# A change to a kernel

A Trainium2 kernel in raw Bass. Each change is traced through the code before it is run; then its result is given, and at the end why.

## The inputs

From the reference program:

~~~python
kernel_name = 'mk_adaln_d1_jaxref_r8_2bd802'
~~~

The reference program's inputs, by name, type and shape:

~~~text
L0_attn_x: float32 [8, 512, 128]
L0_attn_Wqkv: float32 [384, 128]
L0_attn_bqkv: float32 [384]
L0_attn_Wout: float32 [128, 128]
L0_attn_bout: float32 [128]
L0_attn_gamma: float32 [128]
L0_attn_beta: float32 [128]
L0_ffn_ln1_w: float32 [128]
L0_ffn_ln1_b: float32 [128]
L0_ffn_w_qkv: float32 [128, 384]
L0_ffn_w_proj: float32 [128, 128]
L0_ffn_ln2_w: float32 [128]
L0_ffn_ln2_b: float32 [128]
L0_ffn_gate_w: float32 [128, 8]
L0_ffn_gate_b: float32 [8]
L0_ffn_w1: float32 [8, 128, 512]
L0_ffn_w2: float32 [8, 512, 128]
L0_c: float32 [8, 128]
L0_wmod: float32 [128, 768]
~~~

## The kernel

This version passes the check below. Parts that the changes do not touch are left out, as marked.

~~~python
import concourse.bass as bass
from concourse import mybir
from contextlib import ExitStack
F32 = mybir.dt.float32
BF16 = mybir.dt.bfloat16
I32 = mybir.dt.int32
U32 = mybir.dt.uint32
ALU = mybir.AluOpType
ACT = mybir.ActivationFunctionType
AX = mybir.AxisListType.X
P = 128
B = 8
L = 512
D = 128
H = 16
E = D // H
C = L // P
T = B * C
NE = 8
HID = 4 * D
HC = HID // P
MT = T + NE - 1
G = 4
GH = H // G
VW = 32
S = H // 2
KR = 6 * E
LN_EPS = 1e-5
FEAT_EPS = 1e-4
NM = 6
Q_PART = (0, 0, 0, 1, 1, 2)
K_PART = (0, 1, 2, 0, 1, 0)
LIN_HALF = [(p // GH) % 2 for p in range(H)]
LIN_SLOT = [GH * (p // (2 * GH)) + p % GH for p in range(H)]
SOFT_HALF = [(p % GH) // 2 for p in range(H)]
SOFT_SLOT = [2 * (p // GH) + p % 2 for p in range(H)]
C_ID = 0
C_CAUSAL = C_ID + P
C_HMASK = C_CAUSAL + P
# ... lines 40 to 50 stand in the diff
                 ln2_w, ln2_b, gate_w, gate_b, w1, w2, c_in, wmod, consts, out):
    k = Buffers()
    (k.x, k.wqkv, k.bqkv, k.wout, k.bout, k.gamma, k.beta,
     k.ln1_w, k.ln1_b, k.w_qkv, k.w_proj, k.ln2_w, k.ln2_b,
     k.gate_w, k.gate_b, k.w1, k.w2, k.c_in, k.wmod, k.consts, k.out) = (
        x, wqkv, bqkv, wout, bout, gamma, beta, ln1_w, ln1_b, w_qkv, w_proj, ln2_w, ln2_b,
        gate_w, gate_b, w1, w2, c_in, wmod, consts, out)
    top = ExitStack()
    with top:
        def sb(name, shape, dt=F32, ctx=top):
            return ctx.enter_context(nc.sbuf_tensor(name, shape, dt))
        k.bank = [top.enter_context(nc.psum_tensor(f"bank{i}", [P, 4 * P], F32)) for i in range(4)]
        k.pair = [top.enter_context(nc.psum_tensor(f"pair{i}", [P, 8 * P], F32)) for i in range(2)]
        k.bank += [k.pair[0][:, 0:512], k.pair[0][:, 512:1024], k.pair[1][:, 0:512], k.pair[1][:, 512:1024]]
        k.x_all = sb("x_all", [P, T * D])
        k.v_all = sb("v_all", [P, T * D])
        k.fq_all = sb("fq_all", [P, B * L])
        k.h_all = sb("h_all", [P, T * D])
        k.qs = [sb(f"q_stack{i}", [P, S, L], BF16) for i in range(2)]
        k.ks = [sb(f"k_stack{i}", [P, 2, S, L], BF16) for i in range(2)]
        k.vp = [sb(f"values{i}", [P, C, H, E + 1]) for i in range(2)]
        k.s_stk = [top.enter_context(nc.semaphore(f"stacks{i}")) for i in range(2)]
        k.mod4 = sb("mod4", [P, 4 * B * D])
        k.gb_all = sb("gb_all", [P, B * D])
        k.G_OF, k.B_OF, k.CB_OF, k.SB_OF = 0, B * D, 2 * B * D, 3 * B * D
        k.cst = sb("cst", [P, C_ALL])
        k.ident = k.cst[:, C_ID:C_ID + P]
        k.causal = k.cst[:, C_CAUSAL:C_CAUSAL + P]
        k.hmask = k.cst[:, C_HMASK:C_HMASK + H]
        k.wlt = sb("wlt", [P, 3 * D])
        k.woutt = sb("woutt", [P, D])
        k.wsm = sb("wsm", [P, 3 * D])
        k.wproj = sb("wproj", [P, D])
        k.gatew = sb("gatew", [P, NE])
        k.bq2 = sb("bq2", [P, 4])
        k.lnw = sb("lnw", [P, 4])
        k.ca1t = sb("ca1t", [P, B])
        k.sat = sb("sat", [P, B])
        k.rows = sb("rows", [P, 2 * D])
        k.BV, k.BO = k.rows[:, 0:D], k.rows[:, D:2 * D]
        k.gateb = sb("gateb", [P, 1])
        k.spare = sb("spare", [P, U4 + 1])
        k.halfneg = sb("halfneg", [P, C])
        def tiles(ap, n):
            return ap.rearrange("p (c d) -> p c d", c=n)
        def rep(ap, n):
            return ap.unsqueeze(1).to_broadcast([P, n, ap.shape[1]])
        k.parts_dram = nc.dram_tensor("bf16_parts", [B, 6, P, L], BF16).ap()
        k.mod_dram = nc.dram_tensor("modulation", [5, B, D], F32).ap()
        k.rows_dram = nc.dram_tensor("token_rows", [T * P, 3 * D], F32).ap()
        k.tiles, k.rep = tiles, rep
        setup_phase(nc, k)
        linear_prepare(nc, k)
        linear_attend(nc, k)
        softmax_prepare(nc, k)
        with ExitStack() as late:
            k.w1_all = sb("experts_w1", [P, NE * HID], ctx=late)
            k.w2_all = sb("experts_w2", [P, NE * HID], ctx=late)
            k.s_w = late.enter_context(nc.semaphore("experts_weights_in"))
            softmax_attend(nc, k)
            route_phase(nc, k)
def setup_phase(nc, k):
    with ExitStack() as ctx:
        def sb(name, shape, dt=F32):
            return ctx.enter_context(nc.sbuf_tensor(name, shape, dt))
        def sem(name):
            return ctx.enter_context(nc.semaphore(name))
        wl_raw = sb("wl_raw", [P, 3, D])
        wo_raw = sb("wo_raw", [P, D])
        wo_pos = sb("wo_pos", [P, D])
        bv_raw = sb("bv_raw", [P, D])
        ws_raw = sb("ws_raw", [P, 3 * D])
        c_raw = sb("c_raw", [B, D])
        c_exp = sb("c_exp", [B, D])
        c_rec = sb("c_rec", [B, D])
        c_silu = sb("c_silu", [B, D])
        ct = sb("ct", [P, B])
        wm = sb("wm", [P, NM * D])
        gamma_r = sb("gamma_r", [B, D])
        beta_r = sb("beta_r", [B, D])
# ... lines 131 to 162 left out
        with nc.Block() as block:
            @block.sync
            def _(sp):
                for dst, src in ((c_raw[:], k.c_in), (k.cst[:], k.consts), (wm[:], k.wmod)):
# ... lines 167 to 216 left out
            def _(dve):
                step = [0]
                def done(ins):
                    step[0] += 1
                    ins.then_inc(s_v, 1)
                def after():
                    dve.wait_ge(s_v, step[0])
# ... lines 224 to 226 left out
                done(dve.tensor_scalar(c_exp[:], c_exp[:], 1.0, None, ALU.add))
                after()
                done(dve.reciprocal(c_rec[:], c_exp[:]))
                after()
                done(dve.tensor_tensor(c_silu[:], c_raw[:], c_rec[:], ALU.mult))
# ... lines 232 to 237 left out
                done(dve.tensor_scalar(k.ca1t[:], k.bank[2][:, B:2 * B], 1.0, None, ALU.add))
# ... lines 239 to 249 left out
                done(dve.tensor_scalar(sgn[:], gates, 0.0, 2.0, ALU.is_ge, ALU.mult))
                after()
                done(dve.tensor_scalar(sgn[:], sgn[:], -1.0, None, ALU.add))
                after()
                done(dve.tensor_tensor(mag[:], gates, sgn[:], ALU.mult))
                after()
                done(dve.tensor_scalar(mag[:], mag[:], 0.25, None, ALU.max))
                after()
                dve.tensor_tensor(mrow[:, 4, :], mag[:, 1], sgn[:, 1], ALU.mult).then_inc(s_mr, 1)
                done(dve.tensor_tensor(mag[:, 0], mag[:, 0], sgn[:, 0], ALU.mult))
                after()
                dve.tensor_tensor(mrow[:, 0, :], mag[:, 0], gamma_r[:], ALU.mult).then_inc(s_mr, 1)
                dve.tensor_tensor(mrow[:, 1, :], mag[:, 0], beta_r[:], ALU.mult).then_inc(s_mr, 1)
# ... lines 263 to 271 left out
                done(dve.tensor_scalar(k.bq2[:, 2:4], k.bq2[:, 0:2], FEAT_EPS, None, ALU.add))
# ... lines 273 to 275 left out
                after()
# ... lines 277 to 325 left out
def norm_stats(dve, k, st, mv, ve, src, s_st, s_mv, s_ve, rounds, steps=range(STAT_STEPS)):
# ... lines 327 to 329 left out
    for u in steps:
# ... lines 331 to 338 left out
        if u >= 2:
            dve.wait_ge(s_mv, rounds * N + (u - 1) * C)
            dve.tensor_scalar(ve[:, (u - 2) * C:(u - 1) * C], mv[:, (u - 2) * C:(u - 1) * C, 1], LN_EPS, None,
                              ALU.add).then_inc(s_ve, 1)
# ... lines 343 to 345 left out
def linear_prepare(nc, k):
    N = U4 * C
    with ExitStack() as ctx:
        def sb(name, shape, dt=F32):
            return ctx.enter_context(nc.sbuf_tensor(name, shape, dt))
# ... lines 351 to 369 left out
        with nc.Block() as block:
# ... lines 371 to 386 left out
            def _(dve):
# ... lines 388 to 390 left out
                def normalise(it):
                    for i in range(N):
# ... lines 393 to 396 left out
                        dve.tensor_scalar(xn[:, i * D:(i + 1) * D], k.x_all[:, (it * N + i) * D:(it * N + i + 1) * D],
                                          mv[:, i, 0:1], rs[:, i:i + 1], ALU.subtract, ALU.mult).then_inc(s_xn, 1)
                def feature(it, u, z):
                    return k.fq_all[:, (it * U4 + u) * L:(it * U4 + u + 1) * L] if z == 0 else fk[:, u, :]
                def features(it, u):
                    for z in range(2):
# ... lines 403 to 407 left out
                        dve.tensor_scalar(feature(it, u, z), k.bank[4 + 2 * (u % 2) + z][:], k.bq2[:, 2 + z:3 + z],
                                          FEAT_EPS, ALU.add, ALU.max).then_inc(s_rl, 1)
                    for z in range(2):
                        dve.wait_ge(s_rl, it * 2 * U4 + 2 * u + z + 1)
                        dve.scalar_tensor_tensor(feature(it, u, z), ex[:, u % 2, z, :], 1.0, feature(it, u, z),
                                                 ALU.min, ALU.add).then_inc(s_ph, 1)
                def rests(it, u):
                    for z in range(2):
# ... lines 416 to 419 left out
                        dve.tensor_tensor(r1[:, z, :], feature(it, u, z), part(parts, u, z, 0),
                                          ALU.subtract).then_inc(s_r1, 1)
                def values(it):
                    for u in range(U4):
                        dve.wait_ge(s_v, it * U4 + u + 1)
                        cols = slice((it * U4 + u) * C * D, (it * U4 + u + 1) * C * D)
                        dve.tensor_tensor(k.tiles(k.v_all[:, cols], C), k.tiles(k.bank[u][:], C), k.rep(k.BV, C),
                                          ALU.add).then_inc(s_vc, 1)
# ... lines 428 to 444 left out
            def _(pool):
                def last_part(it, u):
                    for z in range(2):
                        pool.wait_ge(s_p2, it * 2 * U4 + 2 * u + z + 1)
                        pool.tensor_tensor(part(parts, u, z, 2), r1[:, z, :], part(parts, u, z, 1),
                                           ALU.subtract).then_inc(s_p3, 1)
# ... lines 451 to 533 left out
def linear_attend(nc, k):
    with ExitStack() as ctx:
        def sb(name, shape, dt=F32):
            return ctx.enter_context(nc.sbuf_tensor(name, shape, dt))
# ... lines 538 to 560 left out
        with nc.Block() as block:
# ... lines 562 to 659 left out
            def _(dve):
                def masked(b, n):
                    wait(dve, s_at, b * NU + n + 1)
                    wait(dve, s_nm, b * NU + n - R4 + 1)
                    dve.tensor_tensor(am[:, n % R4, :, :], k.tiles(b_at[n % 2][:], GH), k.rep(k.causal, GH),
                                      ALU.mult).then_inc(s_am, 1)
                def state(b, u, c):
                    wait(dve, s_sm, b * (C - 1) + c + 1)
                    dve.tensor_tensor(spad[u][:, c, :].rearrange("p (h w) -> p h w", h=H)[:, :, 0:E + 1],
                                      b_state[:, 0:H * (E + 1)].rearrange("p (h w) -> p h w", h=H),
                                      k.hmask.unsqueeze(2).to_broadcast([P, H, E + 1]),
                                      ALU.mult).then_inc(s_sp, 1)
                def normalise(q, c):
                    wait(dve, s_tr, q + 1)
                    heads = b_tr[:].rearrange("p (h w) -> p h w", h=H)
                    dve.tensor_scalar(den[:, c % 2, :], heads[:, :, E], EPS, None, ALU.add).then_inc(s_de, 1)
# ... lines 676 to 678 left out
                    dve.tensor_tensor(on[:, c % 2, :].rearrange("p (h e) -> p h e", h=H), heads[:, :, 0:E],
                                      den[:, c % 2, :].unsqueeze(2).to_broadcast([P, H, E]),
                                      ALU.mult).then_inc(s_on, 1)
                def output(b):
                    wait(dve, s_y, b * C + C)
                    dve.tensor_tensor(k.tiles(k.v_all[:, bass.ds(b * (C * D), C * D)], C), k.tiles(b_y[:], C),
                                      k.rep(k.BO, C), ALU.add).then_inc(s_yc, 1)
# ... lines 686 to 710 left out
            def _(act):
                def values(b, u):
                    wait(act, s_nm, (b - 1) * NU)
                    act.activation(vp[u][:, :, :, 0:E], k.v_all[:, bass.ds(b * (C * D), C * D)]
# ... lines 715 to 735 left out
def softmax_prepare(nc, k):
    N = U4 * C
    with ExitStack() as ctx:
        def sb(name, shape, dt=F32):
            return ctx.enter_context(nc.sbuf_tensor(name, shape, dt))
# ... lines 741 to 757 left out
        with nc.Block() as block:
# ... lines 759 to 774 left out
            def _(dve):
                LAYERS = ((k.v_all, k.x_all, k.G_OF), (k.x_all, k.h_all, k.CB_OF))
# ... lines 777 to 781 left out
                def scaled(it, m):
                    src, _, gain = LAYERS[m]
                    norm_stats(dve, k, st, mv[:, m], ve, lambda i: tile(src, it, i), s_st, s_mv, s_ve, it * 3 + m)
                    for i in range(N):
                        dve.scalar_tensor_tensor(tmp[:, i * D:(i + 1) * D], tile(src, it, i), mv[:, m, i, 0:1],
                                                 row(it, i, gain), ALU.subtract, ALU.mult).then_inc(s_t1, 1)
                def shifted(it, m):
                    dst = LAYERS[m][1]
                    for i in range(N):
# ... lines 791 to 795 left out
                        dve.scalar_tensor_tensor(tile(dst, it, i), tmp[:, i * D:(i + 1) * D], rs[:, m, i:i + 1],
                                                 tile(k.x_all, it, i) if m == 0 else row(it, i, k.SB_OF),
                                                 ALU.mult, ALU.add).then_inc(s_ln, 1)
                    dve.wait_ge(s_ln, (it * 2 + m + 1) * N)
                def normalised(it):
                    norm_stats(dve, k, st, mv[:, 2], ve, lambda i: tile(k.h_all, it, i), s_st, s_mv, s_ve, it * 3 + 2)
                    for i in range(N):
# ... lines 803 to 806 left out
                        dve.tensor_scalar(xn[:, i * D:(i + 1) * D], tile(k.h_all, it, i),
                                          mv[:, 2, i, 0:1], rs[:, 2, i:i + 1], ALU.subtract, ALU.mult).then_inc(s_xn, 1)
                def rests(it, u):
                    for z in range(2):
# ... lines 811 to 813 left out
                        dve.tensor_tensor(r1[:, z, :], k.bank[4 + 2 * (u % 2) + z][:], part(parts, u, z, 0),
                                          ALU.subtract).then_inc(s_r1, 1)
# ... lines 816 to 830 left out
            def _(pool):
                def first(it):
                    for u in range(U4):
                        b = it * U4 + u
                        xu = k.tiles(k.x_all[:, b * C * D:(b + 1) * C * D], C)
                        pool.tensor_tensor(xu, xu, k.rep(k.mod4[:, k.B_OF + b * D:k.B_OF + (b + 1) * D], C),
                                           ALU.add).then_inc(s_z, 1)
                        rstd(pool, k, rs[:, 0], ve, u, s_ve, s_rs, it * 3)
                first(0)
                for it in range(ROUNDS):
# ... lines 841 to 845 left out
                    for n in range(2 * U4):
                        u, z = n // 2, n % 2
                        pool.wait_ge(s_p2, it * 2 * U4 + n + 1)
                        pool.tensor_tensor(part(parts, u, z, 2), r1[:, z, :], part(parts, u, z, 1),
                                           ALU.subtract).then_inc(s_p3, 1)
            @block.scalar
            def _(act):
                act.sem_inc(s_vc, 1)
                with act.Fori(0, B // U4) as it:
# ... lines 855 to 858 left out
                    for u in range(U4):
# ... lines 860 to 870 left out
                        act.activation(k.v_all[:, bass.ds(it * (N * D) + u * C * D, C * D)], k.bank[u][:],
# ... lines 872 to 894 left out
def softmax_attend(nc, k):
    with ExitStack() as ctx:
        def sb(name, shape, dt=F32):
            return ctx.enter_context(nc.sbuf_tensor(name, shape, dt))
# ... lines 899 to 919 left out
        with nc.Block() as block:
# ... lines 921 to 949 left out
            def _(pool):
                def body(it, first, last):
                    for u in range(2):
                        b = it * 2 + u
                        wait(pool, s_pv, (b - 1) * (G * C))
                        for c in range(C):
                            pool.tensor_copy(vp[u][:, c, :, 0:E],
                                             k.v_all[:, bass.ds(b * (C * D) + c * D, D)].rearrange("p (h e) -> p h e", h=H)
# ... lines 958 to 1048 left out
            def _(dve):
                def maximum(i, n, x):
# ... lines 1051 to 1053 left out
                    dve.reduce_max(mx[:, i % 2, col:col + 1], b_m[x % 2][:], AX).then_inc(s_mr, 1)
                def normalise(i, n):
# ... lines 1056 to 1060 left out
                    dve.tensor_tensor(on[:, c % 2, :].rearrange("p (h e) -> p h e", h=H), heads[:, :, 0:E],
                                      den[:, c % 2, :].unsqueeze(2).to_broadcast([P, H, E]), ALU.mult).then_inc(s_fo, 1)
                def add(i, n):
# ... lines 1064 to 1066 left out
                    dve.tensor_tensor(y, y, b_misc[:, 0:P], ALU.add).then_inc(s_fh, 1)
                def body(it, first, last):
                    for i in range(NG):
# ... lines 1070 to 1072 left out
                        for kt in range(C):
# ... lines 1074 to 1076 left out
                            if kt == 0 and not (first and i <= G):
                                add(i - 1, n - 1)
# ... lines 1079 to 1088 left out
                add(NG - 1, B * G - 1)
                for c in range(C):
                    normalise(c, B * G + c)
                    add(c, B * G + c)
# ... lines 1093 to 1126 left out
def route_phase(nc, k):
    with ExitStack() as ctx:
        def sb(name, shape, dt=F32):
            return ctx.enter_context(nc.sbuf_tensor(name, shape, dt))
        k.logits_t = k.v_all[0:NE, :]
        k.token_u = sb("e_token_u", [P, MT], U32)
        k.fetch_u = sb("e_fetch_u", [P, MT], U32)
        k.expert_i = sb("e_expert_i", [P, MT], I32)
# ... lines 1135 to 1140 left out
def gate(nc, k):
    N = U4 * C
    with ExitStack() as ctx:
        def sb(name, shape, dt=F32):
            return ctx.enter_context(nc.sbuf_tensor(name, shape, dt))
# ... lines 1146 to 1156 left out
        s_tr, s_ht = sem("e_transposed"), sem("e_transposed_out")
        s_gr = sem("e_gates_stored")
        s_gl, s_lt = sem("e_gate_products"), sem("e_logits_out")
        with nc.Block() as block:
            @block.sync
            def _(sp):
                for u in range(U4):
                    sp.sem_inc(s_cp[u], 16)
                for b in range(B):
                    sp.dma_start(token_rows(k, b * C, C, 1), k.rep(k.gb_all[:, b * D:(b + 1) * D], C)).then_inc(s_gr, 16)
                with sp.Fori(0, B // U4) as it:
                    for u in range(U4):
                        sp.wait_ge(s_xn, it * N + (u + 1) * C)
                        sp.dma_start(token_rows(k, it * N + u * C, C, 0),
                                     k.tiles(xn[:, u * C * D:(u + 1) * C * D], C)).then_inc(s_cp[u], 16)
                for u in range(U4):
                    sp.wait_ge(s_cp[u], 16 * (B // U4) + 16)
                sp.wait_ge(s_gr, 16 * B)
            @block.vector
            def _(dve):
                with dve.Fori(0, B // U4) as it:
                    norm_stats(dve, k, st, mv, ve, lambda i: k.h_all[:, bass.ds(it * (N * D) + i * D, D)],
                               s_st, s_mv, s_ve, it)
                    dve.wait_ge(s_tr, it * U4 + 1)
                    for i in range(N):
                        if i % C == 0:
                            dve.wait_ge(s_rs, it * U4 + i // C + 1)
                            dve.wait_ge(s_cp[i // C], it * 16 + 16)
                        dve.tensor_scalar(xn[:, i * D:(i + 1) * D], k.h_all[:, bass.ds(it * (N * D) + i * D, D)],
                                          mv[:, i, 0:1], rs[:, i:i + 1], ALU.subtract, ALU.mult).then_inc(s_xn, 1)
            @block.gpsimd
            def _(pool):
                with pool.Fori(0, B // U4) as it:
                    for u in range(U4):
                        rstd(pool, k, rs, ve, u, s_ve, s_rs, it)
            @block.scalar
            def _(act):
                with act.Fori(0, B // U4) as it:
                    for u in range(U4):
                        act.wait_ge(s_tr, it * U4 + u + 2)
                        act.activation(ht[:, u * L:(u + 1) * L], k.bank[u][:], ACT.Identity,
                                       bias=k.lnw[:, 3:4], scale=k.lnw[:, 2:3]).then_inc(s_ht, 1)
                    for u in range(U4):
                        act.wait_ge(s_gl, it * U4 + u + 1)
                        act.activation(k.logits_t[:, bass.ds((it * U4 + u) * L, L)], k.bank[4 + u][0:NE, :],
                                       ACT.Identity, bias=k.gateb[0:NE, :]).then_inc(s_lt, 1)
            @block.tensor
            def _(pe):
                pe.sem_inc(s_tr, 1)
                with pe.Fori(0, B // U4) as it:
                    def turn(u):
                        pe.wait_ge(s_xn, it * N + (u + 1) * C)
                        for c in range(C):
                            i = u * C + c
                            last = pe.transpose(k.bank[u][:, c * P:(c + 1) * P], xn[:, i * D:(i + 1) * D], k.ident)
                        last.then_inc(s_tr, 1)
                    turn(0)
                    for u in range(U4):
                        if u + 1 < U4:
                            turn(u + 1)
                        pe.wait_ge(s_ht, it * U4 + u + 1)
                        pe.matmul(k.bank[4 + u][0:NE, :], k.gatew[:], ht[:, u * L:(u + 1) * L],
                                  start=True, stop=True).then_inc(s_gl, 1)
                    pe.wait_ge(s_lt, it * U4 + U4)
def sort_tokens(nc, k):
    with ExitStack() as ctx:
        def sb(name, shape, dt=F32):
            return ctx.enter_context(nc.sbuf_tensor(name, shape, dt))
        def sem(name):
            return ctx.enter_context(nc.semaphore(name))
        mx = sb("f_mx", [P, T])
        eq = sb("f_eq", [P, T, NE])
        oh = sb("f_onehot", [P, T, NE])
        tot = sb("f_tot", [P, T * NE])
        cum = [sb(f"f_cum{i}", [P, T * NE]) for i in range(2)]
        over = sb("f_over", [P, NE, T])
        used = sb("f_used", [P, NE])
        ends = [sb(f"f_ends{i}", [P, NE]) for i in range(2)]
        base = sb("f_base", [P, NE])
        row = sb("f_row", [P, T, NE])
# ... lines 1237 to 1258 stand in the diff
            return ap.unsqueeze(2).to_broadcast([P, ap.shape[1], n])
        with nc.Block() as block:
            @block.vector
            def _(dve):
                step = [0]
                def done(ins):
                    step[0] += 1
                    ins.then_inc(s_v, 1)
                def after():
                    dve.wait_ge(s_v, step[0])
                def running_sums(src, bufs, n, width):
                    d, i = 1, 0
                    while d < n:
                        dst, w = bufs[i % 2], d * width
                        done(dve.tensor_tensor(dst[:, w:], src[:, w:], src[:, :(n - d) * width], ALU.add))
                        done(dve.tensor_copy(dst[:, 0:w], src[:, 0:w]))
                        after()
                        src, d, i = dst, 2 * d, i + 1
                    return src
                lg = k.tiles(k.bank[4][:, 0:T * NE], T)
                dve.wait_ge(s_lg, 1)
                done(dve.reduce_max(mx[:], lg, AX))
                after()
                done(dve.tensor_tensor(eq[:], lg, across(mx[:], NE), ALU.is_equal))
                after()
                done(dve.tensor_tensor(eq[:], eq[:], k.rep(FIRST, T), ALU.mult))
                after()
                done(dve.reduce_max(mx[:], eq[:], AX))
                after()
                dve.tensor_tensor(oh[:], eq[:], across(mx[:], NE), ALU.is_equal).then_inc(s_oh, 1)
                dve.wait_ge(s_pr, 1)
                done(dve.tensor_copy(tot[:], k.bank[1][:, 0:T * NE]))
                after()
                sums = running_sums(tot[:], [c[:] for c in cum], T, NE)
                count = sums[:, (T - 1) * NE:T * NE]
                done(dve.tensor_tensor(over[:], across(count, T), k.rep(STARTS[:, 0:T], NE), ALU.is_gt))
                after()
                done(dve.reduce_sum(used[:], over[:], AX))
                after()
                end = running_sums(used[:], [c[:] for c in ends], NE, 1)
                done(dve.tensor_tensor(base[:], end, used[:], ALU.subtract))
                after()
                done(dve.tensor_scalar(base[:], base[:], float(P), None, ALU.mult))
                done(dve.tensor_tensor(flat(row[:]), k.bank[0][:, 0:T * NE], tot[:], ALU.subtract))
                after()
                done(dve.tensor_tensor(flat(row[:]), flat(row[:]), sums, ALU.add))
                after()
                done(dve.tensor_tensor(row[:], row[:], k.rep(base[:], T), ALU.add))
                after()
                done(dve.tensor_tensor(row[:], row[:], oh[:], ALU.mult))
# ... lines 1309 to 1327 stand in the diff
                after()
                done(dve.tensor_scalar(expert[:], expert[:], float(NE - 1), None, ALU.min))
# ... lines 1330 to 1338 stand in the diff
                after()
                done(dve.tensor_copy(k.fetch_u[:], token[:]))
                after()
            @block.sync
            def _(sp):
                for b in range(B):
                    sp.wait_ge(s_xy, b + 1)
                    sp.dma_start(token_rows(k, b * C, C, 2), k.tiles(k.x_all[:, b * C * D:(b + 1) * C * D], C)
                                 ).then_inc(s_xs, 16)
                sp.wait_ge(s_xs, 16 * B)
            @block.gpsimd
            def _(pool):
                for b in range(B):
                    cols = slice(b * C * D, (b + 1) * C * D)
                    pool.tensor_tensor(k.tiles(k.fq_all[:, cols], C), k.tiles(k.h_all[:, cols], C),
                                       k.rep(k.gb_all[:, b * D:(b + 1) * D], C), ALU.mult).then_inc(s_gy, 1)
                    pool.wait_ge(s_gy, b + 1)
                    pool.tensor_tensor(k.x_all[:, cols], k.x_all[:, cols], k.fq_all[:, cols], ALU.add).then_inc(s_xy, 1)
            @block.tensor
            def _(pe):
                for t in range(T):
                    last = pe.transpose(k.bank[4][:, t * NE:(t + 1) * NE], k.logits_t[:, t * P:(t + 1) * P],
                                        k.ident[0:NE, 0:NE])
                last.then_inc(s_lg, 1)
                pe.wait_ge(s_oh, 1)
# ... lines 1364 to 1373 stand in the diff
BEHIND = 6
def run_experts(nc, k):
    with ExitStack() as ctx:
        def sb(name, shape, dt=F32):
            return ctx.enter_context(nc.sbuf_tensor(name, shape, dt))
        def sem(name):
            return ctx.enter_context(nc.semaphore(name))
        xin = [sb(f"g_in{i}", [P, 3 * D]) for i in range(RG)]
        xt = [sb(f"g_xt{i}", [P, P]) for i in range(R3)]
        w1c = [sb(f"g_w1_{i}", [P, HID]) for i in range(R3)]
        hid = [sb(f"g_hid{i}", [P, HC * P]) for i in range(R3)]
        gated = [sb(f"g_gated{i}", [P, D]) for i in range(R3)]
        yo = [sb(f"g_out{i}", [P, D]) for i in range(R3)]
        s_in = [sem(f"g_tile_in{i}") for i in range(RG)]
        s_st = [sem(f"g_tile_stored{i}") for i in range(R3)]
        s_t, s_xt, s_w1, s_up, s_g, s_dn, s_gt, s_yo = (
            sem("g_transposed"), sem("g_xt_ready"), sem("g_w1_ready"), sem("g_up_products"),
            sem("g_hidden_ready"), sem("g_down_products"), sem("g_gated"), sem("g_tile_out"))
        b_up = [k.bank[i] for i in range(R3)]
        b_dn = [k.bank[R3 + i] for i in range(R3)]
        b_t = k.bank[2 * R3]
        HEAD = MT % RG + RG
        def staged(eng, body):
            for j in range(HEAD):
                body(j, j % RG, j // RG)
            with eng.Fori(0, MT // RG - 2) as it:
                for i in range(HEAD, HEAD + RG):
                    body(it * RG + i, i % RG, it + i // RG)
            for j in range(MT - RG, MT):
                body(j, j % RG, j // RG)
        def expert_of(eng, j):
            return eng.value_load(k.expert_i[0:1, bass.ds(j, 1)], min_val=0, max_val=NE - 1)
        with nc.Block() as block:
            @block.gpsimd
            def _(pool):
                out_rows = k.out.rearrange("b l d -> (b l) d")
                def tokens(numbers, j):
                    return bass.IndirectOffsetOnAxis(ap=numbers[:, j:j + 1], axis=0)
                def gather(j):
                    wait(pool, s_yo, j - RG + 1)
                    pool.indirect_dma_start(xin[j % RG][:], None, k.rows_dram, tokens(k.fetch_u, j),
                                            bounds_check=T * P - 1, oob_is_err=False).then_inc(s_in[j % RG], 16)
                def scatter(j):
                    wait(pool, s_yo, j + 1)
                    pool.indirect_dma_start(out_rows, tokens(k.token_u, j), yo[j % R3][:], None,
                                            bounds_check=T * P - 1, oob_is_err=False).then_inc(s_st[j % R3], 16)
                for j in range(MT + BEHIND):
                    if j < MT:
                        gather(j)
                    if j >= BEHIND:
                        scatter(j - BEHIND)
                for i in range(R3):
                    pool.wait_ge(s_st[i], 16 * (MT // R3))
            @block.tensor
            def _(pe):
                def turn(j, v, w):
                    wait(pe, s_in[v], w * 16 + 16)
                    wait(pe, s_xt, j)
                    pe.transpose(b_t[:, 0:P], xin[v][:, 0:D], k.ident).then_inc(s_t, 1)
                def up(j, v):
                    u = v % R3
                    wait(pe, s_xt, j + 1)
                    wait(pe, s_w1, j + 1)
                    for c in range(HC):
                        last = pe.matmul(b_up[u][:, c * P:(c + 1) * P], w1c[u][:, c * P:(c + 1) * P], xt[u][:],
                                         start=True, stop=True)
                    last.then_inc(s_up, 1)
                def down(j, v):
                    u = v % R3
                    e = expert_of(pe, j)
                    wait(pe, s_g, j + 1)
                    wait(pe, s_gt, j - R3 + 1)
                    for c in range(HC):
                        last = pe.matmul(b_dn[u][:, 0:D], hid[u][:, c * P:(c + 1) * P],
                                         k.w2_all[:, bass.ds(e * HID + c * D, D)], start=(c == 0), stop=(c == HC - 1))
                    last.then_inc(s_dn, 1)
                def body(j, v, w):
                    up(j, v)
                    if not (isinstance(j, int) and j == MT - 1):
                        turn(j + 1, (v + 1) % RG, w + (v + 1) // RG)
                    if not (isinstance(j, int) and j == 0):
                        down(j - 1, (v - 1) % RG)
                turn(0, 0, 0)
                pe.wait_ge(k.s_w, 16 * 2 * NE)
                staged(pe, body)
                down(MT - 1, (MT - 1) % RG)
            @block.vector
            def _(dve):
                def out(j, v, w):
                    u = v % R3
                    wait(dve, s_dn, j + 1)
                    dve.tensor_tensor(gated[u][:], b_dn[u][:, 0:D], xin[v][:, D:2 * D], ALU.mult).then_inc(s_gt, 1)
                    wait(dve, s_gt, j + 1)
                    wait(dve, s_st[u], (w * (RG // R3) + v // R3) * 16)
                    dve.tensor_tensor(yo[u][:], gated[u][:], xin[v][:, 2 * D:3 * D], ALU.add).then_inc(s_yo, 1)
                def weights(j, v):
                    e = expert_of(dve, j)
                    wait(dve, s_up, j - R3 + 1)
                    dve.tensor_copy(w1c[v % R3][:], k.w1_all[:, bass.ds(e * HID, HID)]).then_inc(s_w1, 1)
                def body(j, v, w):
                    wait(dve, s_t, j + 1)
                    dve.tensor_scalar(xt[v % R3][:], b_t[:, 0:P], k.lnw[:, 2:3], k.lnw[:, 3:4], ALU.mult, ALU.add
                                      ).then_inc(s_xt, 1)
                    if not (isinstance(j, int) and j == MT - 1):
                        weights(j + 1, (v + 1) % RG)
                    if not (isinstance(j, int) and j < 2):
                        out(j - 2, (v - 2) % RG, w - (v < 2))
                dve.wait_ge(k.s_w, 16 * 2 * NE)
                weights(0, 0)
                staged(dve, body)
                for j in (MT - 2, MT - 1):
                    out(j, j % RG, j // RG)
            @block.scalar
            def _(act):
                def body(j, v, w):
                    wait(act, s_up, j + 1)
                    act.activation(hid[v % R3][:], b_up[v % R3][:], ACT.Gelu_apprx_tanh).then_inc(s_g, 1)
                staged(act, body)
_INS = ['L0_attn_x', 'L0_attn_Wqkv', 'L0_attn_bqkv', 'L0_attn_Wout', 'L0_attn_bout', 'L0_attn_gamma', 'L0_attn_beta',
        'L0_ffn_ln1_w', 'L0_ffn_ln1_b', 'L0_ffn_w_qkv', 'L0_ffn_w_proj', 'L0_ffn_ln2_w', 'L0_ffn_ln2_b',
        'L0_ffn_gate_w', 'L0_ffn_gate_b', 'L0_ffn_w1', 'L0_ffn_w2', 'L0_c', 'L0_wmod']
def constants():
    import numpy as np
    c = np.zeros((P, C_ALL), np.float32)
    p = np.arange(P)[:, None]
    m = np.arange(P)[None, :]
    pos = np.arange(H)[None, :]
    c[:, C_ID:C_ID + P] = p == m
    c[:, C_CAUSAL:C_CAUSAL + P] = p <= m
    slot_position = 2 * GH * (p % S // GH) + GH * (p // 64) + p % S % GH
# ... lines 1504 to 1514 stand in the diff
    import concourse.bacc as _bacc
    from concourse import mybir as _mybir
    from concourse.bass_utils import run_bass_kernel_spmd as _run
    nc = _bacc.Bacc("TRN2", target_bir_lowering=False, num_devices=1)
    arrays, args = {}, []
    for name, a in [(n, inputs[n]) for n in _INS] + [("consts", constants())]:
        a = _np.ascontiguousarray(a)
        arrays[f"in_{name}_dram"] = a
        args.append(nc.dram_tensor(f"in_{name}_dram", a.shape, _mybir.dt.from_np(a.dtype), kind="ExternalInput").ap())
    out = nc.dram_tensor("out_0_dram", (B, L, D), F32, kind="ExternalOutput").ap()
    adaln_kernel(nc, *args, out)
    r = _run(nc, [arrays], core_ids=[0])
    return r.results[0]["out_0_dram"]
~~~

## The check

Each version is built for the chip and then run in the instruction-level simulator with its race detector on. The run must end, and the outputs must be finite and agree with the reference within bounds. A version can fail by a data race, a semaphore race, a deadlock, NaN or inf, wrong values, a read of memory that it has not written, or a refusal by the build. The simulator fills memory that was never written with NaN and refuses most reads of bytes that still belong to an earlier tile.

## Change 1, to the kernel above

~~~diff
--- before.py
+++ after.py
@@ -40,11 +40,10 @@
 C_BEFORE = C_HMASK + H
 C_ONES = C_BEFORE + P
 C_STARTS = C_ONES + P
-C_INDEX = C_STARTS + MT + 1
+C_INDEX = C_STARTS + MT
 C_FIRST = C_INDEX + P
 C_LEFT = C_FIRST + NE
-C_ROW = C_LEFT + T
-C_ALL = C_ROW + 1
+C_ALL = C_LEFT + T
 class Buffers:
     pass
 def adaln_kernel(nc, x, wqkv, bqkv, wout, bout, gamma, beta, ln1_w, ln1_b, w_qkv, w_proj,
@@ -1237,22 +1236,22 @@
         place = sb("f_place", [P, T])
         past = sb("f_past", [P, MT, NE])
         expert = sb("f_expert", [P, MT])
-        begun = sb("f_begun", [P, T, MT + 1], BF16)
-        inside = sb("f_inside", [P, T, MT], BF16)
-        ids = sb("f_ids", [P, T, 2, MT], BF16)
-        tile_of = sb("f_tile_of", [P, T])
+        inside = sb("f_inside", [P, T, MT])
+        ids = sb("f_ids", [P, T, MT])
+        begin = sb("f_begin", [P, T])
         at = sb("f_at", [P, T])
-        perm = sb("f_perm", [P, T, P], BF16)
+        perm = k.v_all[:].rearrange("p (t m) -> p t m", t=T)
         token = sb("f_token", [P, MT])
         s_oh, s_pr, s_v, s_id = sem("f_onehot_ready"), sem("f_products"), sem("f_vector_step"), sem("f_ids_ready")
         s_pm, s_tk = sem("f_permutations"), sem("f_tokens")
         s_lg, s_xs = sem("f_logits"), sem("f_sums_stored")
         s_gy, s_xy = sem("f_gated"), sem("f_summed")
         FIRST = k.cst[:, C_FIRST:C_FIRST + NE]
-        STARTS = k.cst[:, C_STARTS:C_STARTS + MT + 1]
+        COARSE = 1.5 * 2.0 ** 23 * P
+        PT = 8
+        STARTS = k.cst[:, C_STARTS:C_STARTS + MT]
         INDEX = k.cst[:, C_INDEX:C_INDEX + P]
         LEFT = k.cst[:, C_LEFT:C_LEFT + T]
-        ROW = k.cst[:, C_ROW:C_ROW + 1]
         def flat(ap):
             return ap.rearrange("p t e -> p (t e)")
         def across(ap, n):
@@ -1309,19 +1308,17 @@
                 after()
                 done(dve.reduce_sum(place[:], row[:], AX))
                 after()
-                done(dve.tensor_tensor(begun[:], across(place[:], MT + 1), k.rep(STARTS, T), ALU.is_ge))
-                after()
-                done(dve.reduce_sum(tile_of[:], begun[:], AX))
-                done(dve.tensor_tensor(inside[:], begun[:, :, 0:MT], begun[:, :, 1:MT + 1], ALU.subtract))
-                after()
-                done(dve.tensor_scalar(tile_of[:], tile_of[:], -float(P), float(P), ALU.mult, ALU.add))
-                done(dve.tensor_scalar(ids[:, :, 0, :], inside[:], ROW, None, ALU.mult))
-                done(dve.tensor_tensor(ids[:, :, 1, :], inside[:], across(LEFT, MT), ALU.mult))
-                after()
-                dve.tensor_tensor(at[:], place[:], tile_of[:], ALU.add).then_inc(s_id, 1)
-                dve.wait_ge(s_id, 1)
-                for t in range(T):
-                    dve.tensor_scalar(perm[:, t, :], INDEX, at[:, t:t + 1], None, ALU.is_equal).then_inc(s_pm, 1)
+                done(dve.tensor_scalar(begin[:], place[:], -(P - 1) / 2, COARSE, ALU.add, ALU.add))
+                after()
+                done(dve.tensor_scalar(begin[:], begin[:], -COARSE, None, ALU.add))
+                after()
+                done(dve.tensor_tensor(at[:], place[:], begin[:], ALU.subtract))
+                done(dve.tensor_tensor(inside[:], across(begin[:], MT), k.rep(STARTS, T), ALU.is_equal))
+                after()
+                dve.tensor_tensor(ids[:], inside[:], across(LEFT, MT), ALU.mult).then_inc(s_id, 1)
+                for t in range(0, T, PT):
+                    dve.tensor_tensor(perm[:, t:t + PT, :], k.rep(INDEX, PT), across(at[:, t:t + PT], P), ALU.is_equal
+                                      ).then_inc(s_pm, 1)
                 done(dve.tensor_tensor(past[:], across(INDEX[:, 0:MT], NE), k.rep(end, MT), ALU.is_ge))
                 after()
                 done(dve.reduce_sum(expert[:], past[:], AX))
@@ -1330,9 +1327,7 @@
                 after()
                 done(dve.tensor_copy(k.expert_i[:], expert[:]))
                 dve.wait_ge(s_tk, 1)
-                done(dve.tensor_scalar(token[:], k.bank[2][:, MT:2 * MT], -float(P), float(T * P), ALU.mult, ALU.add))
-                after()
-                done(dve.tensor_tensor(token[:], token[:], k.bank[2][:, 0:MT], ALU.add))
+                done(dve.tensor_scalar(token[:], k.bank[2][:, 0:MT], -1.0, float(T * P), ALU.mult, ALU.add))
                 after()
                 done(dve.tensor_copy(k.token_u[:], token[:]))
                 done(dve.tensor_scalar(token[:], token[:], float(T * P - 1), None, ALU.min))
@@ -1364,10 +1359,11 @@
                 pe.matmul(k.bank[0][:, 0:T * NE], k.cst[:, C_BEFORE:C_BEFORE + P], flat(oh[:]), start=True, stop=True)
                 pe.matmul(k.bank[1][:, 0:T * NE], k.cst[:, C_ONES:C_ONES + P], flat(oh[:]),
                           start=True, stop=True).then_inc(s_pr, 1)
+                pe.wait_ge(s_id, 1)
                 for t in range(T):
-                    pe.wait_ge(s_pm, t + 1)
-                    last = pe.matmul(k.bank[2][:, 0:2 * MT], perm[:, t, :], ids[:, t].rearrange("p i j -> p (i j)"),
-                                     start=(t == 0), stop=(t == T - 1))
+                    if t % PT == 0:
+                        pe.wait_ge(s_pm, t // PT + 1)
+                    last = pe.matmul(k.bank[2][:, 0:MT], perm[:, t, :], ids[:, t], start=(t == 0), stop=(t == T - 1))
                 last.then_inc(s_tk, 1)
 R3 = 3
 RG = 3 * R3
@@ -1504,11 +1500,10 @@
     c[:, C_HMASK:C_HMASK + H] = slot_position == pos
     c[:, C_BEFORE:C_BEFORE + P] = p < m
     c[:, C_ONES:C_ONES + P] = 1.0
-    c[:, C_STARTS:C_STARTS + MT + 1] = P * np.arange(MT + 1)
+    c[:, C_STARTS:C_STARTS + MT] = P * np.arange(MT)
     c[:, C_INDEX:C_INDEX + P] = m
     c[:, C_FIRST:C_FIRST + NE] = NE - np.arange(NE)
-    c[:, C_LEFT:C_LEFT + T] = T - np.arange(T)
-    c[:, C_ROW:C_ROW + 1] = p
+    c[:, C_LEFT:C_LEFT + T] = T * P - P * np.arange(T)[None, :] - p
     return c
 def kernel(**inputs):
     import numpy as _np
~~~

### Trace

1. The diff, hunk by hunk.
 - Constant columns: `C_STARTS` narrows from MT + 1 to MT columns, `C_ROW` goes, and `C_ALL` ends at `C_LEFT + T`.
 - Buffers in `sort_tokens`: `begun`, `tile_of` and the bf16 `perm` go. `inside` and `ids` become fp32 `[P, T, MT]`, `begin` is new, and `perm` becomes a view of `k.v_all`. `COARSE` and `PT = 8` are new and `ROW` goes.
 - Vector stream: the tile start is found by rounding against `COARSE`; four wide compares replace 32 narrow ones on `s_pm`; `s_id` now follows `ids`.
 - Token decode: one `tensor_scalar` from bank 2 columns 0:MT.
 - TensorE: a new wait on `s_id`, an `s_pm` wait every eighth trip, and outputs MT wide in bank 2.
 - `constants()`: `C_STARTS` and `C_LEFT` contents change, and the `C_ROW` fill goes.

2. Sizes first. B = 8 and C = 4 give T = 32, and MT = 32 + 8 - 1 = 39. STARTS fills 39 columns with `P * np.arange(MT)`, so INDEX begins right behind. LEFT is `T * P - P * np.arange(T)[None, :] - p`, shape (1,32) minus (128,1), hence (128,32), which fits the T columns. `c` is allocated with `C_ALL`, as is `k.cst`, and the setup DMA takes all of `k.consts`. The other STARTS reader, `STARTS[:, 0:T]`, stays within 39 columns. No printed line still names `ROW`, `C_ROW`, `begun` or `tile_of`; the omitted lines cannot be checked for them.

3. Space. Per partition the old tiles took 2560 (`begun`) + 2496 (`inside`) + 4992 (`ids`) + 8192 (`perm`) + 128 (`tile_of`) bytes. The new ones take 4992 + 4992 + 128. The allocation shrinks, so nothing can run out here.

4. Does the rounding trick hold? `COARSE = 1.5 * 2.0 ** 23 * P` is 1.5 · 2^30, exact in fp32, in the binade [2^30, 2^31), whose spacing is 2^7 = 128. With `place` = 128k + r, `-(P - 1) / 2` is -63.5, and the first sum is 128k + r - 63.5, exact in fp32.
 - r = 0, k = 0: -63.5 + COARSE lies 63.5 from COARSE and 64.5 from its lower neighbour, so it becomes COARSE.
 - k = 17, r = 127: 2176 + 63.5 rounds to COARSE + 2176.
 - k = 38, r = 127: 4864 + 63.5 rounds to COARSE + 4864.
 No half-way case exists, since the offset never reaches 64. The sum stays far inside the binade. The Trainium skill's VectorE page gives fp32 internal compute, so the second add does round at 128. Its rounding rule is not spelt out there; nearest is what this argument needs. `begin` is fp32, and adding `-COARSE` back is exact.

5. Is `place` zero-based, as step 4 assumes? Bank 0 counts tokens before p within the column of `oh` (`p < m`); `tot` is subtracted and the inclusive `sums` added, giving the exclusive running count. `base` is `end - used`, times 128. The first token of an expert therefore sits exactly on its tile start, r = 0. Since `over` compares counts against the starts 0, 128, and so on, `used` is the rounded-up tile count and at most 39 tiles arise. `begin` always equals one of the 39 starts.

6. Order among the small Vector steps. The skill warns that two consecutive VectorE instructions do not make a read-after-write safe. `place` is followed by `after()`. The first `begin` write has `after()` before the in-place one, and that has `after()` before `at` and `inside`. Both of those go through `done`, and the next `after()` waits for both before `ids` reads `inside` and the compares read `at`. The compares do not read `ids`, so dropping `dve.wait_ge(s_id, 1)` leaves no Vector reader exposed.

7. Could TensorE read `ids` too early? It now waits `pe.wait_ge(s_id, 1)`, and the only increment of `s_id` is the one on the `ids` instruction. `s_pm` gets increments at t = 0, 8, 16, 24, four in all. TensorE waits for 1 at t = 0, 2 at t = 8, 3 at t = 16 and 4 at t = 24. Slices 16..23 come from the third compare, matching the wait of 3. Every wait can be met, and Vector waits on `s_tk` only after all four compares were issued, so no cycle arises.

8. The shared memory is the sharper question: `perm` covers all of `k.v_all`, 32 · 128 = 4096 columns, and `k.logits_t = k.v_all[0:NE, :]` lies in its first eight partitions. The readers are the 32 transposes `k.logits_t[:, t * P:(t + 1) * P]` in this very block. The last one carries `s_lg`, and Vector begins with `dve.wait_ge(s_lg, 1)`. The skill's TensorE page says matmuls complete in program order and that a single increment on the last is sound, a transpose being a matmul there. So every logits read is finished long before the first compare writes.

9. Other users of `v_all` alive now? GpSimd in this block touches `fq_all`, `h_all`, `gb_all` and `x_all`; sync stores `x_all`. `run_experts` names no `v_all`. The logits writers in `gate` are awaited by `pe.wait_ge(s_lt, it * U4 + U4)`, and the gate block precedes; earlier v_all readers lie in earlier blocks. The call lines of `route_phase` are left out, so that sequence is inferred from the data flow.

10. Operand legality. Each compare writes `[P, 8, 128]`: `k.rep(INDEX, PT)` is `[P, 8, 128]`, and `across(at[:, t:t + PT], P)` is `[P, 8, 128]`. `inside` compares `[P, 32, 39]` against `[P, 32, 39]`, and `across(LEFT, MT)` matches. All start at partition 0, so the two-quadrant hang condition does not apply. The token decode reads a single PSUM operand.

11. The products: stationary `perm[:, t, :]` is fp32 128×128, moving `ids[:, t]` is fp32 128×39, and output is 156 bytes inside bank 2, `start` at t = 0 only. No other group uses bank 2 between. Each out[m, j] collects at most one nonzero term, 4096 - 128t - p, times 1.0. These integers exceed what bf16 holds, but both operands are now fp32; the skill gives fp32 accumulation and does not detail the precision of fp32 products. With 13-bit values and ones, any faithful fp32 product is exact.

12. Decode: `-1.0` times the sum plus 4096 yields 128t + p, the row number. An empty place yields 4096, which the scatter drops through `bounds_check=T * P - 1`, and the fetch copy is clamped to 4095. `wait_ge(s_tk, 1)` precedes the read, and `after()` precedes the integer copies. The removed second add took its own `after()` with it, and one remains.

13. Weighing: no fault was found. The riskiest new access is the write of `perm` over the logits in `v_all`; `dve.wait_ge(s_lg, 1)`, met only by the last transpose, closes it. The remaining doubt is the rounding against `COARSE` and the exactness of fp32 products; both follow if the simulator keeps fp32. The forecast is that the version passes.

Verdict before the run: it passes the check (chance of passing: 90 in 100).

### Result

The version passed the check.

## Why change 1 passed

A near version was refused by the build:

~~~text
AssertionError: ran out of SBUF while allocating tensor f_perm (dt.float32[128, 32, 128]); need 16384B, have 12256B (base=217088, top=229344)
  line 111, in adaln_kernel: route_phase(nc, k)
  line 1136, in route_phase: sort_tokens(nc, k)
  line 1244, in sort_tokens: perm = sb("f_perm", [P, T, P])
  line 1224, in sb: return ctx.enter_context(nc.sbuf_tensor(name, shape, dt))
~~~

From that version to this one:

~~~diff
--- before.py
+++ after.py
@@ -41,9 +41,8 @@
 C_ONES = C_BEFORE + P
 C_STARTS = C_ONES + P
-C_INDEX = C_STARTS + MT + 1
+C_INDEX = C_STARTS + MT
 C_FIRST = C_INDEX + P
 C_LEFT = C_FIRST + NE
-C_ROW = C_LEFT + T
-C_ALL = C_ROW + 1
+C_ALL = C_LEFT + T
 class Buffers:
     pass
@@ -1242,5 +1241,5 @@
         begin = sb("f_begin", [P, T])
         at = sb("f_at", [P, T])
-        perm = sb("f_perm", [P, T, P])
+        perm = k.v_all[:].rearrange("p (t m) -> p t m", t=T)
         token = sb("f_token", [P, MT])
         s_oh, s_pr, s_v, s_id = sem("f_onehot_ready"), sem("f_products"), sem("f_vector_step"), sem("f_ids_ready")
@@ -1249,4 +1248,5 @@
         s_gy, s_xy = sem("f_gated"), sem("f_summed")
         FIRST = k.cst[:, C_FIRST:C_FIRST + NE]
+        COARSE = 1.5 * 2.0 ** 23 * P
         PT = 8
         STARTS = k.cst[:, C_STARTS:C_STARTS + MT]
@@ -1309,8 +1309,9 @@
                 done(dve.reduce_sum(place[:], row[:], AX))
                 after()
-                done(dve.tensor_scalar(at[:], place[:], float(P), None, ALU.mod))
-                after()
-                done(dve.tensor_tensor(begin[:], place[:], at[:], ALU.subtract))
-                after()
+                done(dve.tensor_scalar(begin[:], place[:], -(P - 1) / 2, COARSE, ALU.add, ALU.add))
+                after()
+                done(dve.tensor_scalar(begin[:], begin[:], -COARSE, None, ALU.add))
+                after()
+                done(dve.tensor_tensor(at[:], place[:], begin[:], ALU.subtract))
                 done(dve.tensor_tensor(inside[:], across(begin[:], MT), k.rep(STARTS, T), ALU.is_equal))
                 after()
@@ -1500,9 +1501,8 @@
     c[:, C_BEFORE:C_BEFORE + P] = p < m
     c[:, C_ONES:C_ONES + P] = 1.0
-    c[:, C_STARTS:C_STARTS + MT + 1] = P * np.arange(MT + 1)
+    c[:, C_STARTS:C_STARTS + MT] = P * np.arange(MT)
     c[:, C_INDEX:C_INDEX + P] = m
     c[:, C_FIRST:C_FIRST + NE] = NE - np.arange(NE)
-    c[:, C_LEFT:C_LEFT + T] = T * P - (P * np.arange(T)[None, :] + p)
-    c[:, C_ROW:C_ROW + 1] = p
+    c[:, C_LEFT:C_LEFT + T] = T * P - P * np.arange(T)[None, :] - p
     return c
 def kernel(**inputs):
~~~

The risk is in space and in shared bytes. An fp32 permutation tile needs 32 × 128 × 4 = 16384 bytes a partition. The near version allocated it with `perm = sb("f_perm", [P, T, P])`, and its message says 16384B were needed and 12256B were left, 4128 short.

This version writes `perm = k.v_all[:].rearrange("p (t m) -> p t m", t=T)`. `v_all` holds T * D = 4096 fp32 columns, so the view fits exactly and allocates nothing. The two constant columns also dropped hold only 8 bytes.

The view lies over `k.logits_t = k.v_all[0:NE, :]`. `dve.wait_ge(s_lg, 1)` guards those bytes: only the last logits transpose raises `s_lg`, and the Trainium skill's TensorE page says MATMULs complete in program order, so all 32 reads are over before the first compare writes. That the view is safe rests on the code and that page; the space limit comes from the message. The near version stopped at the allocation, so its `ALU.mod` step was not run.

The trace in hindsight. The forecast was right. Step 8 decided it: the view over `v_all` and the `s_lg` wait. Step 3 recounts correctly: 18368 bytes of old tiles against 10112, because `perm` no longer takes space. Step 4's rounding (64 never reached), step 5's 39 tiles, step 7's four increments and step 11's 156 bytes also recount correctly. Step 9 rested on left-out lines of `route_phase`. The pass settles, for the simulator only, the doubts of steps 4 and 11 on the rounding against `COARSE` and on fp32 products; the chip was not run.

To carry over. When a scratch tile becomes a view of an older buffer to save space, check that the view fits in bytes and that a wait, an explicit drain or a barrier covers the last read and the last write under every other name for those bytes before the first new write.
